# A change to a kernel

A Trainium2 kernel in Tile. Each change is traced through the code before it is run; then its result is given, and at the end why.

## The inputs

The reference program's inputs, by name, type and shape:

~~~text
x: float32 [1, 256, 256, 128]
L0_conv_ln_scale: float32 [128]
L0_conv_ln_bias: float32 [128]
L0_conv_Wq: float32 [128, 128]
L0_conv_Wk: float32 [128, 128]
L0_conv_Wv: float32 [128, 128]
L0_conv_Wb: float32 [128, 4]
L0_conv_Wg: float32 [128, 128]
L0_conv_Wo: float32 [128, 128]
L1_conv_Wf: float32 [128, 128]
L1_conv_bf: float32 [128]
L1_conv_Wi: float32 [128, 128]
L1_conv_bi: float32 [128]
L1_conv_Wd: float32 [128, 128]
L1_conv_bd: float32 [128]
L1_conv_A_real: float32 [64, 7, 7]
L1_conv_A_imag: float32 [64, 7, 7]
L1_conv_B_real: float32 [64, 7, 7]
L1_conv_B_imag: float32 [64, 7, 7]
L2_conv_ln_in_w: float32 [128]
L2_conv_ln_in_b: float32 [128]
L2_conv_p_in_w: float32 [256, 128]
L2_conv_g_in_w: float32 [256, 128]
L2_conv_ln_out_w: float32 [128]
L2_conv_ln_out_b: float32 [128]
L2_conv_p_out_w: float32 [128, 128]
L2_conv_g_out_w: float32 [128, 128]
L3_conv_kernel: float32 [3, 3, 128, 128]
L3_conv_bias: float32 [128]
L3_conv_W: float32 [128, 128]
~~~

## The kernel

This version passes the check below. Parts that the changes do not touch are left out, as marked.

~~~python
import math
from contextlib import ExitStack
import numpy as np
import concourse.bass as bass
from concourse import mybir
from concourse._compat import with_exitstack
F32 = mybir.dt.float32
AF = mybir.ActivationFunctionType
ALU = mybir.AluOpType
AX = mybir.AxisListType
PSUM = bass.MemoryType.PSUM
DRAM = bass.MemoryType.DRAM
NOSYNC = mybir.DependencyInfo(mybir.DependencyClass.NoSync, mybir.DependencyReason.DATA)
P = 128
N = 256
NPIX = N * N
NCH = NPIX // 512
NH, HD = 4, 32
KS = 7
HC = P // 2
# ... lines 21 to 24 left out
class Kernel:
# ... lines 26 to 41 left out
    def mm(self, out, lhsT, rhs, start=True, stop=True):
        return self.nc.tensor.matmul(out, lhsT, rhs, start=start, stop=stop)
# ... lines 44 to 55 left out
    def group_affine(self, pool, psum, stats, group, tag, whole=False, shift=None, mv=None, busy=8):
# ... lines 57 to 59 left out
        pin = self.tc.keep_in_program_order
        pm = psum.tile([P, 2], F32, name=f"pm{tag}", tag="gn")
        self.keep_busy(psum, busy)
        pin(self.mm(pm[:, 0:1], group, mv[:, 0:1]))
# ... lines 64 to 69 left out
        nc.vector.scalar_tensor_tensor(v, d, d, mv[:, 1:2], ALU.mult, ALU.add)
        pv = psum.tile([P, 2], F32, name=f"pv{tag}", tag="gn")
        pin(self.mm(pv[:, 0:1], group, v))
# ... lines 73 to 77 left out
        nc.vector.scalar_tensor_tensor(ab[:, 1:2], mg, -1.0, ab[:, 0:1], ALU.mult, ALU.mult)
# ... lines 79 to 81 left out
    def mean_variance(self, pool, stats, tag, shift):
        nc = self.nc
        mv = pool.tile([P, 2], F32, name=f"mv{tag}")
        if shift is None:
# ... lines 86 to 88 left out
            nc.vector.scalar_tensor_tensor(mv, last, 0.125, e8, ALU.mult, ALU.add)
            nc.vector.tensor_tensor(dd[:, 0:1], e[:, 0:1], last[:, 0:1], ALU.subtract)
            nc.vector.scalar_tensor_tensor(dd[:, 1:2], dd[:, 0:1], 7 / 64, dd[:, 0:1], ALU.mult, ALU.mult)
            nc.vector.tensor_tensor(mv[:, 1:2], mv[:, 1:2], dd[:, 1:2], ALU.add)
        else:
            nc.vector.tensor_reduce(mv, stats, AX.X, ALU.add)
            nc.vector.tensor_scalar_mul(mv, mv, 1.0 / NPIX)
            e = pool.tile([P, 2], F32, name=f"me{tag}")
            nc.vector.tensor_tensor(e[:, 0:1], mv[:, 0:1], shift, ALU.add)
            nc.vector.tensor_tensor(e[:, 1:2], e[:, 0:1], e[:, 0:1], ALU.mult)
            nc.vector.tensor_tensor(mv[:, 1:2], mv[:, 1:2], e[:, 1:2], ALU.subtract)
        return mv
    def early_statistics(self, stats, tag):
        nc, pin = self.nc, self.tc.keep_in_program_order
        e, e8 = self.early[tag]
        pin(nc.vector.bn_aggr(e, stats[:, :NCH * 7 // 8]))
        pin(nc.vector.tensor_scalar_mul(e8, e, 0.875))
# ... lines 106 to 113 left out
    def layer_norm(self, out, src, lc, cb, work, psum, key):
# ... lines 115 to 125 left out
        nc.vector.scalar_tensor_tensor(out, zc, cb, rs, ALU.add, ALU.mult)
# ... lines 127 to 134 left out
    def kernel_rows(self, sp, ps, HD_):
        nc, I = self.nc, self.i
# ... lines 137 to 143 left out
        pin = lambda f: lambda *a, **k: self.tc.keep_in_program_order(f(*a, **k))
        def spectrum(g):
# ... lines 146 to 149 left out
            for j in range(2):
                for k in range(4):
                    pin(self.mm)(ph[32 * k:32 * k + 32, j], ka[n][:, CG * k + g0 + j, :], tu)
            pin(nc.scalar.copy)(H[n][:, :, g0:g0 + 2].rearrange("q u c -> q c u"), ph)
# ... lines 154 to 157 left out
    def statistics(self, wp, weights, HD_, kept, src):
        nc, I = self.nc, self.i
        V = nc.vector
# ... lines 161 to 163 left out
        with ExitStack() as c:
# ... lines 165 to 170 left out
            ones = sp.tile([P, P], F32, name="ones0")
            V.memset(ones, 1.0)
            psh = ps.tile([P, 4, P], F32, name="psh", tag="ph", bufs=2)
            self.mm(psh[:, 0], ones[0:1], row)
# ... lines 175 to 177 left out
            pin = lambda f: lambda *a, **k: self.tc.keep_in_program_order(f(*a, **k))
            last, count = None, [0, 0]
            def add_up(*pair):
                for h in range(2):
                    for j, t in enumerate(pair):
                        if t is not None:
                            o = 64 * j + 32 * h
                            pin(self.mm)(acc[o:o + 32], ones[:, :32], t[:, h * 512:(h + 1) * 512],
# ... lines 186 to 189 left out
            for n, m in enumerate(order):
# ... lines 191 to 195 left out
                for b in range(2):
                    xs = io.tile([P, 1024], F32, name="xs")
                    pin(V.tensor_tensor)(xs.rearrange("p (t c) -> p t c", t=8), xin[:, b].rearrange("p (t c) -> p t c", t=8),
                                    sh.unsqueeze(1).to_broadcast([P, 8, P]), ALU.subtract)
                    sq = io.tile([P, 1024], F32, name="sqx")
                    pin(self.act)(sq, xs, AF.Square)
# ... lines 202 to 223 left out
            V.tensor_tensor(e, mv[:, 0:1], mv[:, 0:1], ALU.mult)
            V.tensor_tensor(mv[:, 1:2], mv[:, 1:2], e, ALU.subtract)
            V.tensor_tensor(mv[:, 0:1], mv[:, 0:1], shc, ALU.add)
        return mv, weights
    def attention_weights(self, wp):
        nc, tc, I = self.nc, self.tc, self.i
# ... lines 230 to 234 left out
        w, wb, raws = {}, {}, {nm: load(I["L0_conv_W" + nm], "raw" + nm) for nm in "qkvgb"}
# ... lines 236 to 238 left out
        with self.pool(name="awp", bufs=1, space=PSUM) as ps0:
            for nm, f in (("q", -1.0 / math.sqrt(HD)), ("k", 1.0), ("v", 1.0), ("g", 1.0), ("b", -1.0)):
                raw = raws[nm]
                m = raw.shape[1]
                pb = ps0.tile([P, 2], F32, name="pb" + nm, tag="gn")
                self.mm(pb[:m, 0:1], raw, lnb)
                wb[nm] = wp.tile([m, 1], F32, name="wb" + nm)
                nc.vector.tensor_scalar_mul(wb[nm], pb[:m, 0:1], 0.5 if nm == "g" else f)
                w[nm] = wp.tile([P, m], F32, name="w" + nm)
                nc.vector.tensor_scalar(w[nm], raw, lns, f, ALU.mult, ALU.mult)
# ... lines 249 to 251 left out
        for nm, f in (("q", -1.0 / math.sqrt(HD)), ("b", -1.0)):
            nc.vector.tensor_scalar_mul(w[nm], raws[nm], f)
        w.update((nm, raws[nm]) for nm in "kvg")
# ... lines 255 to 259 left out
        nc, I = self.nc, self.i
# ... lines 261 to 280 left out
    def attention(self, wp, later, xT, x1T, znT, biasD, HD_, stats1, shift1):
        nc, tc, I = self.nc, self.tc, self.i
        V = nc.vector
# ... lines 284 to 286 left out
        with ExitStack() as c:
# ... lines 288 to 310 left out
            pin = lambda f: lambda *a, **k: tc.keep_in_program_order(f(*a, **k))
            mm, act, tt, ts, copy = pin(self.mm), pin(self.act), pin(V.tensor_tensor), pin(V.tensor_scalar_add), pin(V.tensor_copy)
            transpose, acopy = pin(nc.tensor.transpose), pin(nc.scalar.copy)
# ... lines 314 to 348 left out
            def normalise(m):
# ... lines 350 to 353 left out
                for b in range(2):
                    z = zn[m][:, b * 1024:(b + 1) * 1024]
                    tt(z, zs[m, b], pr[b], ALU.mult)
                    nc.gpsimd.tensor_scalar(z, z, lns, lnb, ALU.mult, ALU.add)
# ... lines 358 to 397 left out
            with tc.If(flag > 0) as branch:
                self.attend_bounded(xT, x1T, znT, bias, first, w, wo, stats1, shift1)
            self.last = {}
            with branch.Else():
                self.attend_any(xT, x1T, znT, bias, w, wo, stats1, shift1)
            self.last = {}
    def bounded(self, wp, raws, w, wb, m32):
        nc, tc = self.nc, self.tc
        V = nc.vector
        with ExitStack() as c:
            sp = c.enter_context(self.pool(name="bd", bufs=1))
            ps = c.enter_context(self.pool(name="bdp", bufs=2, space=PSUM))
            wide = sp.tile([P, P], F32, name="wide")
            V.tensor_copy(wide.rearrange("c (h d) -> c h d", h=NH), w["b"].unsqueeze(2).to_broadcast([P, NH, HD]))
            bcol = {}
            sums = sp.tile([P, 8], F32, name="sums")
            junk = sp.tile([P, P], F32, name="junk")
            gram = {}
            for nm, t in (("q", w["q"]), ("k", w["k"]), ("g", w["g"]), ("b", wide)):
                pg = ps.tile([P, P], F32, name="gram" + nm, tag="bd")
                self.mm(pg, t, t)
                gram[nm] = sp.tile([P, P], F32, name="gr" + nm)
                V.tensor_copy(gram[nm], pg)
            V.tensor_tensor(junk, gram["q"], gram["k"], ALU.mult)
            V.tensor_tensor(junk, junk, m32, ALU.mult)
            V.tensor_reduce(sums[:, 0:1], junk, AX.X, ALU.add)
            for n, nm in ((1, "q"), (2, "k"), (5, "g"), (6, "b")):
                j2 = sp.tile([P, P], F32, name="j" + nm)
                V.tensor_tensor(j2, gram[nm], self.ident, ALU.mult)
                V.tensor_reduce(sums[:, n:n + 1], j2, AX.X, ALU.add)
            V.tensor_tensor(sums[:, 3:4], wb["q"], wb["q"], ALU.mult)
            V.tensor_tensor(sums[:, 4:5], wb["k"], wb["k"], ALU.mult)
            pb = ps.tile([P, P], F32, name="pbw", tag="bd")
            rawb = sp.tile([P, P], F32, name="rawb")
            V.tensor_copy(rawb.rearrange("c (h d) -> c h d", h=NH), raws["b"].unsqueeze(2).to_broadcast([P, NH, HD]))
            self.mm(pb[:, 0:1], rawb, self.lnb)
            cst = sp.tile([P, 2], F32, name="cst")
            V.tensor_copy(cst[:, 0:1], pb[:, 0:1])
            V.tensor_copy(cst[:, 1:2], wb["g"])
            c2 = sp.tile([P, 2], F32, name="c2")
            V.tensor_tensor(c2, cst, cst, ALU.mult)
            ph = ps.tile([P, P], F32, name="phs", tag="bd")[:, :5]
            self.mm(ph, m32, sums[:, 0:5])
            hs = sp.tile([P, 5], F32, name="hs5")
            V.tensor_copy(hs, ph)
            t = sp.tile([P, 8], F32, name="terms")
            V.tensor_scalar_mul(t[:, 0:1], hs[:, 0:1], float(P * P))
            V.tensor_tensor(t[:, 1:2], hs[:, 1:2], hs[:, 4:5], ALU.mult)
            V.tensor_tensor(t[:, 2:3], hs[:, 2:3], hs[:, 3:4], ALU.mult)
            V.tensor_scalar_mul(t[:, 1:3], t[:, 1:3], float(P))
            V.tensor_tensor(t[:, 3:4], hs[:, 3:4], hs[:, 4:5], ALU.mult)
            V.tensor_scalar_mul(t[:, 4:6], sums[:, 5:7], float(P))
            V.tensor_copy(t[:, 6:8], c2)
            self.chain("table", self.act(t, t, AF.Sqrt))
            tot = sp.tile([P, 1], F32, name="tot")
            V.tensor_reduce(tot, t, AX.X, ALU.add)
            pt = ps.tile([P, P], F32, name="ptot", tag="bd")[:1]
            nc.tensor.transpose(pt, tot, self.ident)
            top = sp.tile([1, 2], F32, name="top")
            V.tensor_reduce(top[:, 0:1], pt, AX.X, ALU.max)
            V.tensor_scalar(top[:, 1:2], top[:, 0:1], 30.0, 0.0, ALU.is_lt, ALU.add)
            fl = wp.tile([1, 1], mybir.dt.int32, name="flag")
            V.tensor_copy(fl, top[:, 1:2])
            return fl
    def attend_bounded(self, xT, x1T, znT, bias, first, w, wo, stats1, shift1):
        nc, tc = self.nc, self.tc
        V = nc.vector
        with ExitStack() as c:
            cp = c.enter_context(self.pool(name="f0", bufs=1))
            tab = nc.scalar.preload_act_table_set(LN_EXP)
            def act(*a, **k):
                ins = self.act(*a, **k)
                tc.add_manual_dep(ins.ins, tab.ins.name, NOSYNC, reason="table")
                return ins
            ones = cp.tile([P, HD], F32, name="ones")
            V.memset(ones, 1.0)
            bT = cp.tile([P, NH, 2, N], F32, name="bT")
            io = c.enter_context(self.pool(name="f2", bufs=2))
            pj = c.enter_context(self.pool(name="f3", bufs=3))
            hp = c.enter_context(self.pool(name="f4", bufs=2))
# ... lines 478 to 484 stand in the diff
                if m not in loaded:
                    cols = slice(m * 1024, m * 1024 + 1024)
                    zn = io.tile([P, 1024], F32, name="zn2")
                    nc.sync.dma_start(zn, znT[:, cols])
                    xr = io.tile([P, 1024], F32, name="xr", bufs=3)
                    nc.sync.dma_start(xr, xT[:, cols])
                    loaded[m] = zn, xr
                s = slice((rp % 2) * 512, (rp % 2) * 512 + 512)
                return tuple(x[:, s] for x in loaded[m])
            def project(rp, nm):
                if rp >= N // 2:
                    return
                z = chunk(rp)[0]
                o = pj.tile([P, 4, P] if nm == "v" else [P, 512], F32, name="t" + nm)
                if nm == "v":
                    pv = ps.tile([P, 4, P], F32, name="ppv", tag="pj")
                    for ch in range(4):
                        mm(pv[:, ch, :], z[:, ch * P:(ch + 1) * P], w["v"])
                    act_i(o, pv, AF.Identity)
                else:
                    pp = ps.tile([P, 512], F32, name="pp" + nm, tag="pj")
                    mm(pp, w[nm], z)
                    if nm == "g":
                        act_t(o, pp, AF.Exp, scale=-1.0)
                    else:
                        act_i(o, pp, AF.Identity)
                t[rp, nm] = o
            def score(i):
                if i >= N:
                    return
                q, k, r = t[i // 2, "q"], t[i // 2, "k"], i % 2
                sc = [ps.tile([P, 2, 2, N], F32, name="sc", tag="sc") for _ in range(2)]
                for kc in range(2):
                    for h in range(NH):
                        hs = slice(h * HD, (h + 1) * HD)
                        mm(sc[h // 2][:, h % 2, kc, :], k[hs, r * N + kc * P:r * N + (kc + 1) * P],
                                q[hs, r * N:(r + 1) * N])
                for p2 in range(2):
                    e[i, p2] = sc[p2]
            def biased(i, p2):
                if i < N:
                    if not p2:
                        es[i] = hp.tile([P, NH, 2, N], F32, name="e", bufs=4)
                    hs = slice(2 * p2, 2 * p2 + 2)
                    tt(es[i][:, hs], e[i, p2], bT[:, hs], ALU.add)
            def exponent(i, p2):
                if i < N:
                    x = es[i][:, 2 * p2:2 * p2 + 2]
# ... lines 533 to 553 stand in the diff
                    act_t(dn[rp], dn[rp], AF.Exp, scale=-1.0)
# ... lines 555 to 561 stand in the diff
                xr = chunk(rp)[1]
                if rp % 2 == 0:
# ... lines 564 to 570 stand in the diff
                    nc.gpsimd.dma_start(x1T[:, (rp - 1) * 512:(rp + 1) * 512], x1)
            def squares(rp):
                if rp >= 0:
                    junk = hp.tile([P, 512], F32, name="junk", bufs=1)
                    s = slice((rp % 2) * 512, (rp % 2) * 512 + 512)
                    act_t(junk, x1s[rp // 2][:, s], AF.Square, bias=shift1, accum_out=stats1[:, 1, rp:rp + 1])
            for rp in range(2):
                for nm in "qkgv":
                    project(rp, nm)
            for h in range(0, NH, 2):
                pt = ps.tile([P, 2, 2, 2, P], F32, name="pbt", tag="sc")
                for k in range(2):
                    for jc in range(2):
                        for kc in range(2):
                            tc.keep_in_program_order(
                                nc.tensor.transpose(pt[:, k, kc, jc, :], bias[:, jc, h + k, kc * P:(kc + 1) * P], self.ident))
                tc.keep_in_program_order(
                    V.tensor_copy(bT[:, h:h + 2].rearrange("p h k j -> p (h k j)"), pt.rearrange("p h k a j -> p (h k a j)")))
            for i in range(2):
                score(i)
                for p2 in range(2):
                    biased(i, p2)
# ... lines 593 to 610 stand in the diff
                for p2 in range(2):
                    biased(b + 2, p2)
                    exponent(b + 2, p2)
                values(rp)
                gated(rp)
            rp = N // 2 - 1
            inverse(rp - 1)
            fold(N - 2)
            fold(N - 1)
            divide(rp - 1)
            values(rp)
            gated(rp)
            output(rp - 1)
            inverse(rp)
            squares(rp - 1)
            divide(rp)
            output(rp)
            squares(rp)
    def attend_any(self, xT, x1T, znT, bias, w, wo, stats1, shift1):
        nc, tc = self.nc, self.tc
        with ExitStack() as c:
            io = c.enter_context(self.pool(name="a2", bufs=2))
            pj = c.enter_context(self.pool(name="a2w", bufs=2))
            hp = c.enter_context(self.pool(name="a2h", bufs=4))
            cp = c.enter_context(self.pool(name="g0", bufs=1))
            parts = cp.tile([P, N // 2, 6], F32, name="parts")
            mv, m2 = cp.tile([P, 2], F32, name="mvany"), cp.tile([P, 1], F32, name="m2any")
            ps = c.enter_context(self.pool(name="a2s", bufs=2, space=PSUM))
            with tc.For_i(0, N // 2) as rp:
                zn = io.tile([P, 512], F32, name="zn2")
                nc.sync.dma_start(zn, znT[:, bass.ds(rp * 512, 512)])
                xr = io.tile([P, 512], F32, name="xr")
                nc.sync.dma_start(xr, xT[:, bass.ds(rp * 512, 512)])
                x1 = io.tile([P, 512], F32, name="x1")
                self.attend(rp, zn, xr, x1, w, wo["h"], bias, pj, hp, ps, parts)
                nc.sync.dma_start(x1T[:, bass.ds(rp * 512, 512)], x1)
            V = nc.vector
            V.bn_aggr(mv, parts)
            V.tensor_tensor(m2, mv[:, 0:1], shift1, ALU.add)
            V.scalar_tensor_tensor(mv[:, 1:2], m2, m2, mv[:, 1:2], ALU.mult, ALU.add)
            V.memset(stats1, 0.0)
            V.tensor_scalar_mul(stats1[:, :, 0], mv, float(NPIX))
    def attend(self, rp, zn, xr, x1, w, wo, bias, pj, hp, ps, stats1):
        nc = self.nc
        z = zn
        proj = {}
        for nm in ("q", "k", "g"):
            pp = ps.tile([P, 512], F32, name="pp" + nm, tag="pj")
            self.mm(pp, w[nm], z)
            t = pj.tile([P, 512], F32, name="t" + nm)
            if nm == "q":
                nc.scalar.copy(t, pp)
            elif nm == "k":
                nc.vector.tensor_copy(t, pp)
            else:
                self.act(t, pp, AF.Tanh, scale=0.5)
                nc.vector.tensor_scalar_add(t, t, 1.0)
            proj[nm] = t
        pv = ps.tile([P, 4, P], F32, name="ppv", tag="pj")
        for ch in range(4):
            self.mm(pv[:, ch, :], z[:, ch * P:(ch + 1) * P], w["v"])
        v = pj.tile([P, 4, P], F32, name="tv")
        nc.scalar.copy(v, pv)
        q, k = proj["q"], proj["k"]
        po = ps.tile([P, 2, N], F32, name="po", tag="po", bufs=1)
        for r in range(2):
            for h in range(NH):
                hs = slice(h * HD, (h + 1) * HD)
                sc = ps.tile([P, 2, N], F32, name="sc", tag="sc", bufs=3)
                for jc in range(2):
                    c0 = r * N + jc * P
                    self.mm(sc[:, jc, :], q[hs, c0:c0 + P], k[hs, r * N:(r + 1) * N])
                st = hp.tile([P, 2, N], F32, name="st")
                nc.vector.tensor_tensor(st, sc, bias[:, :, h, :], ALU.add)
                nm = hp.tile([P, 2], F32, name="nm")
                nc.vector.tensor_reduce(nm, st, AX.X, ALU.min)
                su = hp.tile([P, 2], F32, name="su")
                for jc in range(2):
                    self.act(st[:, jc, :], st[:, jc, :], AF.Exp, bias=nm[:, jc:jc + 1], scale=-1.0,
                             accum_out=su[:, jc:jc + 1])
# ... lines 691 to 695 left out
                for kc in range(2):
                    for jc in range(2):
                        self.mm(pe[:, kc, jc * P:(jc + 1) * P], st[:, jc, kc * P:(kc + 1) * P], dg[:, jc, :])
                at = hp.tile([P, 2, N], F32, name="at")
# ... lines 700 to 703 left out
                for kc in range(2):
                    self.mm(po[hs, r, :], v[:, 2 * r + kc, hs], at[:, kc, :], start=kc == 0, stop=kc == 1)
        og = pj.tile([P, 512], F32, name="og")
        nc.vector.tensor_tensor(og, po.rearrange("c r j -> c (r j)"), proj["g"], ALU.mult)
        px = ps.tile([P, 512], F32, name="px", tag="pj")
        self.mm(px, wo, og)
        nc.vector.tensor_tensor(x1, px, xr, ALU.add)
        nc.vector.bn_stats(stats1[:, bass.ds(rp, 1), :].rearrange("p a b -> p (a b)"), x1)
    def recurrence(self, x1T, x2T, HD_, stats1, shift1, stats2, shift2):
        nc, tc, I = self.nc, self.tc, self.i
        V = nc.vector
        MUL, ADD, SUB, MAX = ALU.mult, ALU.add, ALU.subtract, ALU.max
        NB = N // 4
        with ExitStack() as c:
# ... lines 718 to 723 left out
            with self.pool(name="rwp", bufs=2, space=PSUM) as ps0:
# ... lines 725 to 732 left out
                for g, add in (("f", 2.0), ("i", 0.0), ("d", 0.0)):
                    raw, b0 = W["W" + g], W["b" + g]
                    pb = ps0.tile([P, 2], F32, name="rpb" + g, tag="gn")
                    for half in range(2):
                        hs = slice(half * HC, (half + 1) * HC)
                        for ri in range(2):
                            self.mm(pb[hs, ri:ri + 1], raw[:, ri * HC:(ri + 1) * HC], ab[:, 1:2])
                    gb[g] = wp.tile([P, 2], F32, name="gb" + g)
                    V.scalar_tensor_tensor(gb[g], b0, add, pb, ADD, ADD)
# ... lines 742 to 749 left out
            pin = tc.keep_in_program_order
            tables = {AF.Ln: LN_EXP, AF.Exp: LN_EXP, AF.Sigmoid: SIGMOID}
            current = [None]
            def act(out, in_, func, **kw):
                want = tables.get(func)
                if want not in (None, current[0]):
                    pin(nc.scalar.preload_act_table_set(want))
                    current[0] = want
                return pin(self.act(out, in_, func, **kw))
            def load(b):
# ... lines 760 to 766 left out
                d["hs"] = self.first_rows if b == 0 else self.row_transforms(io.tile([P, 2, HC], F32, name="hs"), HD_, b)
# ... lines 768 to 773 left out
            def tt(out, a, b_, op):
                pin(V.tensor_tensor(out, a, b_, op))
            def stt(out, a, k, b_, op0, op1):
                pin(V.scalar_tensor_tensor(out, a, k, b_, op0, op1))
            def gate(d, g):
                z = d["z" + g] = ps.tile([P, 2, 512], F32, name="z" + g, tag="z")
                for ri in range(2):
                    for half in range(2):
                        pin(self.mm(z[half * HC:(half + 1) * HC, ri, :], gw[g][:, ri * HC:(ri + 1) * HC],
                                    d["xf"][:, half * 512:(half + 1) * 512]))
            def spectrum(d, n, name):
                z = d[name] = ps.tile([P, 2, 2, N], F32, name=name, tag="z")
                for r in range(2):
                    o = slice(64 * n + 32 * r, 64 * n + 32 * r + 2 * KS)
                    pin(self.mm(z[:, r].rearrange("p i v -> p (i v)"), d["hs"][o].rearrange("q h c -> q (h c)"), ev[o]))
            def total(d, name, pairs):
                n = len(pairs)
                z = d[name] = ps.tile([P, n, 512], F32, name=name, tag="y" if n == 2 else "s", bufs=1 if n == 2 else 2)
                for i, terms in enumerate(pairs):
                    for k, (m, t) in enumerate(terms):
                        pin(self.mm(z[:, i], m, t, start=k == 0, stop=k == len(terms) - 1))
# ... lines 795 to 812 left out
            def q(d): stt(wide(d, "q", 2), d["ex"], -1.0, d["az"], MUL, MAX)
            def sg(d): act(d["mag"], d["mag"], AF.Sigmoid)
            def s(d): tt(thin(d, "s"), d["mag"], d["inv"], MUL)
# ... lines 816 to 820 left out
            def A(d):
                sb = d["s"].rearrange("p (r v) -> p r v", v=N).unsqueeze(2).to_broadcast([P, 2, 2, N])
                tt(rows(wide(d, "A", 2)), rows(d["ar"]), sb, MUL)
            def A2(d): act(wide(d, "A2"), d["A"], AF.Square)
            def pa(d): total(d, "pa", [[(self.ident, d["A2"][:, 0]), (self.ident, d["A2"][:, 1])]])
            def ff(d): tt(thin(d, "ff"), d["f"][:, 0], d["f"][:, 1], MUL)
            def pf(d): tt(thin(d, "fs"), d["f"][:, 0], d["f"][:, 1], ADD)
            def t(d): tt(thin(d, "t", 2), d["fs"], d["A"][:, 0], MUL)
            def d_(d): tt(thin(d, "d", 2), d["pa"][:, 0], d["ff"], MUL)
            def D_(d): stt(thin(d, "D", 2), d["d"], 1.0, d["t"], ADD, SUB)
# ... lines 831 to 835 left out
            def bx_part(d, i): tt(rows(wide(d, f"p{i}")), d["zb"][:, :, i:i + 1, :].to_broadcast([P, 2, 2, N]), rows(d["xn"]), MUL)
# ... lines 837 to 839 left out
            def qg(d): tt(d["q"], d["q"], d["ig"], MUL)
            def v(d): stt(wide(d, "v", 2), d["q"], 0.1, d["bx"], MUL, MUL)
            def tq2(d): squared(d, "tq2", "t")
            def dn2(d): squared(d, "dn2", "d")
            def tr2(d): stt(thin(d, "tr2"), d["d"], -2.0, d["tq2"], MUL, ADD)
            def u2(d): tt(thin(d, "u2"), d["t"], d["tr2"], MUL)
            def tq4(d): squared(d, "tq4", "tr2")
            def dn4(d): squared(d, "dn4", "dn2")
            def tr4(d): stt(thin(d, "tr4"), d["dn2"], -2.0, d["tq4"], MUL, ADD)
            def u4(d): tt(thin(d, "u4"), d["u2"], d["tr4"], MUL)
            def tq8(d): squared(d, "tq8", "tr4")
            def dn8(d): squared(d, "dn8", "dn4")
            def tr8(d): stt(thin(d, "tr8"), d["dn4"], -2.0, d["tq8"], MUL, ADD)
            def u8(d): tt(thin(d, "u8", 2), d["u4"], d["tr8"], MUL)
            def tq16(d): squared(d, "tq16", "tr8")
            def tr16(d): stt(thin(d, "tr16"), d["dn8"], -2.0, d["tq16"], MUL, ADD)
            def xa(d): stt(thin(d, "g", 2), d["t"], -2.0, d["u8"], ADD, MUL)
            def xb(d): tt(d["g"], d["g"], d["tr16"], SUB)
            def lD(d): act(d["D"], d["D"], AF.Ln)
            def eD(d): act(d["D"], d["D"], AF.Exp, bias=math.log(0.5), scale=-1.0)
            def be(d): stt(d["g"], d["g"], 2.0, d["D"], ADD, MUL)
            def e_(d): stt(d["t"], d["t"], -1.0, d["g"], ADD, MUL)
            def al(d): tt(d["t"], d["u8"], d["t"], SUB)
            def y0(d): tt(wide(d, "y0"), d["A"], both(d["v"][:, 0]), MUL)
            def y1(d): tt(wide(d, "y1"), d["A"], both(d["v"][:, 1]), MUL)
            def av(d): real_and_imaginary(d, "av", d["y0"], d["y1"])
            def yf(d): tt(wide(d, "yf"), d["av"], d["f"], MUL)
            def t1(d): tt(wide(d, "t1"), both(d["t"]), d["v"], MUL)
            def yb(d): tt(d["yf"], d["yf"], both(d["g"]), MUL)
            def pox(d):
                d["po"] = ps.tile([P, 2, 512], F32, name="po", tag="y", bufs=1)
                for half in range(2):
                    pin(self.mm(d["po"][:, half], self.ident, d["xf"][:, half * 512:(half + 1) * 512], stop=False))
            def ordered(d, t, stop):
                for half in range(2):
                    hs = slice(half * HC, (half + 1) * HC)
                    for ri in range(2):
                        pin(self.mm(d["po"][ri * HC:(ri + 1) * HC, half], self.ident[hs, hs], t[hs, ri], start=False, stop=stop))
# ... lines 878 to 884 left out
            def bn(d):
# ... lines 886 to 889 left out
            order = (
# ... lines 891 to 895 left out
                (bx, 1), (tq8, 1), (ig, 1), (tr8, 1), (qg, 1), (bn, 2), (u8, 1), (tq16, 1), (v, 1), (xa, 1), (y1, 1),
# ... lines 897 to 906 left out
    def triangle(self, x2T, x3T, znT, prodD, stats2, shift2, stats3, prepare):
        nc, tc, I = self.nc, self.tc, self.i
        V = nc.vector
        NB, G, CQ = NPIX // 1024, 4, P // 4
        pin = lambda f: lambda *a, **k: tc.keep_in_program_order(f(*a, **k))
        mm, act, copy = pin(self.mm), pin(self.act), pin(nc.scalar.copy)
        tt, ts, stt, bn = pin(V.tensor_tensor), pin(V.tensor_scalar), pin(V.scalar_tensor_tensor), pin(V.bn_stats)
        table, add = pin(nc.scalar.preload_act_table_set), pin(V.tensor_scalar_add)
        flat = lambda t: t.rearrange("p k n -> p (k n)")
        MUL, ADD = ALU.mult, ALU.add
        with ExitStack() as c:
# ... lines 918 to 954 left out
            with ExitStack() as c1:
# ... lines 956 to 963 left out
                def centre(m, b):
# ... lines 965 to 971 left out
                    add(zs[m, b], zc, cb)
# ... lines 973 to 982 left out
                for m in range(NB // 2):
# ... lines 984 to 991 left out
                    for b in range(2):
                        z = zn[:, b * 1024:(b + 1) * 1024]
                        tt(z, zs[m, b], pr[b], MUL)
                        nc.gpsimd.tensor_scalar(z, z, lnw, lnb, MUL, ADD)
                    nc.gpsimd.dma_start(znT[:, m * 2048:(m + 1) * 2048], zn)
            with ExitStack() as c1:
# ... lines 998 to 1002 left out
                for g in range(G):
                    for b in range(NB):
# ... lines 1005 to 1014 left out
                        tt(LR[:, :, :, :, 2 * b:2 * b + 2].rearrange("p a k f x -> p x (a k) f"),
                           rows(z[:, :, 2 * CQ:]), rows(sg), MUL)
                    for d in range(CQ):
                        po = ps.tile([P, 2, 2, P], F32, name="po")
                        for a in range(2):
                            for kc in range(2):
                                mm(po[:, a], LR[:, a, kc, d, :], LR[:, :, kc, CQ + d, :], start=kc == 0, stop=kc == 1)
# ... lines 1022 to 1028 left out
            with ExitStack() as c1:
# ... lines 1030 to 1056 left out
                def stats(h):
                    for k in range(2):
                        o = h * 1024 + k * 512
                        bn(stats3[:, 4 * p + 2 * h + k, :], x3[:, o:o + 512])
# ... lines 1061 to 1074 left out
                for p in range(NB // 2):
# ... lines 1076 to 1078 left out
                    hs = [slice(h * 1024, (h + 1) * 1024) for h in range(2)]
# ... lines 1080 to 1083 left out
                    for h in range(2):
                        on.append(work.tile([P, 1024], F32, name="on"))
                        tt(on[h], d["zs"][h], pr[h], MUL)
# ... lines 1087 to 1094 left out
                    gate = lambda h: stt(ga[h], py[h], wbo, ga[h], ADD, MUL)
# ... lines 1096 to 1098 left out
                    for h in range(2):
                        if last:
                            gate(h)
                        tt(x3[:, hs[h]], ga[h], d["xin"][:, hs[h]], ADD)
# ... lines 1103 to 1109 left out
    def transformed_taps(self, late, kt, wd, bv):
# ... lines 1111 to 1114 left out
        V = nc.vector
        MUL, ADD, SUB = ALU.mult, ALU.add, ALU.subtract
# ... lines 1117 to 1144 left out
    def convolution(self, x3T, stats3, late):
        nc, tc, I = self.nc, self.tc, self.i
        V, G = nc.vector, nc.gpsimd
        MUL, ADD, SUB = ALU.mult, ALU.add, ALU.subtract
# ... lines 1149 to 1270 left out
    def run(self, ctx):
# ... lines 1272 to 1283 left out
        HD_ = dram.tile([2, 2 * KS, 4, N, HC // 4], F32, name="HD")
# ... lines 1285 to 1300 left out
def constants():
# ... lines 1302 to 1309 left out
    a = {"c_ident": eye, "c_center": eye - 1.0 / P, "c_mean": np.full((P, P), 1.0 / P), "c_group4": g4,
         "c_rows": rows, "c_cols": cols,
         "c_block32": c[:, None] // HD == c[None, :] // HD}
# ... lines 1313 to 1348 left out
~~~

## The check

Each version is built for the chip and then run in the instruction-level simulator with its race detector on. The run must end, and the outputs must be finite and agree with the reference within bounds. A version can fail by a data race, a semaphore race, a deadlock, NaN or inf, wrong values, a read of memory that it has not written, or a refusal by the build. The simulator fills memory that was never written with NaN and refuses most reads of bytes that still belong to an earlier tile. Tile gives a tile its slot at its first write; tiles of one tag take their slots in the order in which the code first writes them, while other ready work may be reordered; a deadlock over slots is found when the kernel is built. The race detector takes semaphore waits and drains, with what follows from them, as order. Queue order serves between TensorE's matmuls and transposes, except in the row-tile case below; on another engine it does not order a compute instruction's write after an earlier compute instruction's read, whatever the distance. It also counts as data races, when nothing orders them, two engines on one PSUM bank and 32-partition quadrant, reads included; two matmuls from different row tiles of one tiling mode into one bank and quadrant; and two Pool instructions in which different Q7 cores both read or both write the same 16 partitions, the cores being counted from each operand's start partition. A wait on an engine's compute instruction covers its earlier compute instructions. Most reads of SBUF or PSUM bytes last written under another tensor's name are refused, padding included.

## Change 1, to the kernel above

~~~diff
--- before.py
+++ after.py
@@ -478,7 +478,7 @@
             ps = c.enter_context(self.pool(name="f5", bufs=2, space=PSUM))
             pin = lambda f: lambda *a, **k: tc.keep_in_program_order(f(*a, **k))
             mm, act_t, act_i = pin(self.mm), pin(act), pin(self.act)
-            tt, stt, bn = pin(V.tensor_tensor), pin(V.scalar_tensor_tensor), pin(V.bn_stats)
+            tt, stt, add = pin(V.tensor_tensor), pin(V.scalar_tensor_tensor), pin(nc.gpsimd.tensor_tensor)
             loaded, t, e, es, ks, nd, dn, og, x1s = {0: first}, {}, {}, {}, {}, {}, {}, {}, {}
             def chunk(rp):
                 m = rp // 2
@@ -533,21 +533,22 @@
                     act_t(x, x, AF.Exp, scale=-1.0)
             def fold(i):
                 x = ks[i] = hp.tile([P, NH, N], F32, name="ks")
-                tt(x, es[i][:, :, 0], es[i][:, :, 1], ALU.add)
+                add(x, es[i][:, :, 0], es[i][:, :, 1], ALU.add)
             def values(rp):
                 v = t[rp, "v"]
-                nd[rp] = ps.tile([P, 2, 2, N], F32, name="nd", **({"tag": "sc"} if rp == N // 2 - 1 else {"bufs": 1}))
+                nd[rp] = [ps.tile([P, 2, N], F32, name=f"nd{r}", tag=f"nd{r}", bufs=1) for r in range(2)]
                 for r in range(2):
                     i = 2 * rp + r
                     for kc in range(2):
                         for h in range(NH):
                             hs = slice(h * HD, (h + 1) * HD)
-                            mm(nd[rp][hs, r, 0], v[:, 2 * r + kc, hs], es[i][:, h, kc], start=kc == 0, stop=kc == 1)
+                            mm(nd[rp][r][hs, 0], v[:, 2 * r + kc, hs], es[i][:, h, kc], start=kc == 0, stop=kc == 1)
                     for h in range(NH):
-                        mm(nd[rp][h * HD:(h + 1) * HD, r, 1], ones, ks[i][:, h])
+                        mm(nd[rp][r][h * HD:(h + 1) * HD, 1], ones, ks[i][:, h])
             def gated(rp):
                 d = dn[rp] = hp.tile([P, 2, N], F32, name="dn")
-                stt(d, t[rp, "g"].rearrange("p (r n) -> p r n", r=2), 1.0, nd[rp][:, :, 1], ALU.add, ALU.mult)
+                for r in range(2):
+                    stt(d[:, r], t[rp, "g"][:, r * N:(r + 1) * N], 1.0, nd[rp][r][:, 1], ALU.add, ALU.mult)
             def inverse(rp):
                 if rp >= 0:
                     act_t(dn[rp], dn[rp], AF.Ln)
@@ -555,7 +556,8 @@
             def divide(rp):
                 if rp >= 0:
                     og[rp] = pj.tile([P, 512], F32, name="og")
-                    tt(og[rp].rearrange("p (r n) -> p r n", r=2), nd[rp][:, :, 0], dn[rp], ALU.mult)
+                    for r in range(2):
+                        tt(og[rp][:, r * N:(r + 1) * N], nd[rp][r][:, 0], dn[rp][:, r], ALU.mult)
             def output(rp):
                 if rp < 0:
                     return
@@ -564,7 +566,7 @@
                     x1s[rp // 2] = io.tile([P, 1024], F32, name="x1")
                 x1 = x1s[rp // 2]
                 s = slice((rp % 2) * 512, (rp % 2) * 512 + 512)
-                px = ps.tile([P, 512], F32, name="px", tag="pj")
+                px = ps.tile([P, 512], F32, name="px", **({"tag": "nd1", "bufs": 1} if rp < N // 2 - 2 else {"tag": "pj"}))
                 mm(px, wo["f"], og[rp])
                 stt(x1[:, s], px, 1.0, xr, ALU.mult, ALU.add, accum_out=stats1[:, 0, rp:rp + 1])
                 if rp % 2 == 1:
@@ -593,18 +595,19 @@
                     exponent(i, p2)
             for rp in range(N // 2 - 1):
                 a, b = 2 * rp, 2 * rp + 1
+                fold(a)
+                fold(b)
                 score(a + 2)
                 inverse(rp - 1)
                 biased(a + 2, 0)
+                divide(rp - 1)
                 biased(a + 2, 1)
-                divide(rp - 1)
                 for nm in "qkvg":
+                    if nm == "v":
+                        output(rp - 1)
                     if nm == "g":
                         exponent(a + 2, 0)
                     project(rp + 2, nm)
-                fold(a)
-                fold(b)
-                output(rp - 1)
                 score(b + 2)
                 exponent(a + 2, 1)
                 squares(rp - 1)
~~~

### Trace

1. The hunks, in order.
- H1: `bn` is dropped; `add` is `nc.gpsimd.tensor_tensor`, pinned.
- H2a: `fold` moves to GpSimd; it reads `es[i]` (tag `e`, bufs 4) and writes `ks` (pool `f4`, bufs 2).
- H2b: `nd[rp]` becomes two [P,2,N] PSUM tiles, tags `nd0` and `nd1`, bufs 1. The last trip no longer uses tag `sc`.
- H2c: `gated` becomes two `stt`, one per r.
- H3: `divide` becomes two `tt`, one per r.
- H4: `px` takes tag `nd1` for rp < 126, else `pj`.
- H5: in the loop, `fold(a)` and `fold(b)` go to the top, `divide(rp-1)` goes before `biased(a+2,1)`, and `output(rp-1)` goes before `project(rp+2,"v")`. The epilogue is unchanged.

2. H1. No printed line of `attend_bounded` uses `bn`; `output` uses `stt` with `accum_out`. The name is free.

3. PSUM space. [P,2,256] fp32 is 2048 bytes per partition, one bank. `sc` is [P,2,2,256], 4096 bytes, 2 banks × 2 bufs = 4. `pj` is 1 bank × 2 = 2. `nd0` is 1 and `nd1` is 1, with `px` [P,512] also 2048 bytes. The total is 8 banks, 16384 bytes, the same as the old 4 + 2 + 2. It fits exactly.

4. Legality of the GpSimd `fold`. `es[i]` and `ks` are both tiles of `hp`, in SBUF, so no PSUM operand reaches GpSimd. Output [P,4,256] and inputs `es[i][:, :, 0]`, `es[i][:, :, 1]` agree in shape. All operands start at partition 0 over 128 partitions, so core k handles partitions 16k to 16k+15 in both `fold(a)` and `fold(b)`. No 16 partitions are shared by different cores.

5. Are `es[a]` and `es[b]` complete at the top of the trip? For rp = 0 the prologue runs `biased` and `exponent` for i = 0, 1 and both p2. For rp = 50 (a = 100, b = 101), trip 49 ran `exponent(100,0)`, `exponent(100,1)` and, at its end, `exponent(101,p2)`. Tile orders these reads after the ScalarE writes. `ks` slots: ks[100] and ks[101] reuse those of ks[98] and ks[99], read by `values(49)`, which precedes in program order. Four `es` tiles are live (100 to 103) in 4 slots, and es[98], es[99] were last read in trip 49.

6. Accumulation bits in `nd[rp][r]`. kc = 0 with start clears bank × quadrant h, kc = 1 adds, and then `mm(nd[rp][r][h*HD:(h+1)*HD, 1], ones, ...)` starts again after the first group is complete. The Trainium skill, page "PSUM — Partial Sum Buffer", states that a first matmul clears bits only, not data. Columns 0 to 255 keep their sums. All of these matmuls contract over 128 partitions, so they share one row tile.

7. Tag `nd1` in the loop, one slot. First-write order: trip 0 writes nd1(0). Trip 1 runs `divide(0)`, the last reader of nd1(0), then `output(0)` writes px(0), the `stt` reads it, and `values(1)` writes nd1(1). A middle trip repeats this: `divide(49)`, px(49), nd1(50). The last loop trip is rp = 126: `output(125)` has 125 < 126 and takes `nd1`, then `values(126)` writes nd1(126). Every release precedes the next first write in program order. `divide` still follows `inverse(rp-1)`, so `dn` is inverted when read.

8. `sc` slots with `divide(rp-1)` placed before `biased(a+2,1)`. `score(a+2)` needs the slots freed by `biased(b,p2)` of the previous trip. `divide` waits on `inverse` on ScalarE, which waits on `gated(rp-1)`, an earlier VectorE instruction. No cycle forms here.

9. `pj` slots. In trip rp the order is ppq, ppk, ppv, ppg, each evacuated by the `act` that follows it. `og` has 3 slots and one or two are live. `xr` of `chunk(rp-1)` has bufs 3: at rp = 50, `project(52,"q")` loads m = 26 while m = 24 is still read by `output(49)` and m = 25 is live. That makes three tiles in three slots.

10. Epilogue, rp = 127: `inverse(126)`, `fold(254)`, `fold(255)`, `divide(126)`, `values(127)`. Does `values(127)` lack a slot now that the `sc` tag is gone? nd0(126) and nd1(126) are last read by `divide(rp - 1)`, which stands before `values(rp)`. Both slots free up in time. `output(126)` comes after `values(127)` while nd1(127) is live until `divide(127)`. On tag `nd1` this would form a cycle only if `divide(127)` depended on it, but 126 < 126 is false, so px(126) takes `pj`. So does px(127). In trip 126, `project(128, ...)` returns early and `pj` is free. ks[254] and ks[255] wait on `values(126)`, which is earlier.

11. Indices in `gated` and `divide`. `t[rp,"g"][:, r*256:(r+1)*256]` is [P,256], as is `nd[rp][r][:, 1]`. This is the same pairing as the old `"p (r n) -> p r n"` view with `nd[rp][:, :, 1]`. Both halves of `dn` and `og` are written before `inverse` and `mm(px, wo["f"], og[rp])` read them whole. Each VectorE instruction has one PSUM input.

12. Bank sharing between px and nd1. px(rp-1) is wholly written by one start matmul over 128 partitions × 512 columns before the `stt` reads it under its own name. nd1(rp) has both halves written in all four quadrants before `gated`. TensorE's write into the shared slot waits for the release, which depends on the VectorE readers. `gated`'s read of `nd[rp][0]` may overlap TensorE writing `nd[rp][1]`, which is a different tile in a different bank.

13. Neighbours on GpSimd. The `x1T` store `nc.gpsimd.dma_start` for odd rp now shares the queue with `fold`. The store of `output(rp-1)` waits on the VectorE `stt` of trip rp, and the folds of trip rp+1 come after it in program order. If the unpinned store is placed later, it still depends only on earlier work. The Trainium skill, page "SBUF — State Buffer", says a VectorE instruction with two SBUF inputs and a GpSimd reader of SBUF block each other on the shared port, which costs time only. The waits of the old VectorE `fold` are regenerated as cross-engine waits from the tile accesses. `keep_in_program_order` and `self.act` are not printed.

14. Weighing. No fault was found in space, slot order, initialisation or indexing, and the arithmetic is the same fp32 add on another engine. The riskiest new access is px on the single `nd1` slot. It is closed by `divide(rp - 1)` preceding `output(rp - 1)` in the loop and by `rp < N // 2 - 2` sending the last two outputs to `pj`. The forecast is a pass.

Verdict before the run: it passes the check (chance of passing: 85 in 100).

### Result

The version passed the check. It also gave the right result on a Trainium2 chip.

## Why change 1 passed

A near version deadlocked:

~~~text
DeadlockException: Deadlock detected!
Tile px_15520 (needed by I-15521, InstMatmult from kernel.py::43) is waiting for a slot of tag 'nd1' of pool 'f5' (bufs=1); all of that tag's slots are held by nd1_15491.
If the tiles on a line above must be live at the same time, raise bufs= for their tag or give some of them another tag.
  line 1348, in kernel: with tile.TileContext(nc) as tc:
~~~

From that version to this one:

~~~diff
--- before.py
+++ after.py
@@ -567,5 +567,5 @@
                 x1 = x1s[rp // 2]
                 s = slice((rp % 2) * 512, (rp % 2) * 512 + 512)
-                px = ps.tile([P, 512], F32, name="px", tag="nd1", bufs=1)
+                px = ps.tile([P, 512], F32, name="px", **({"tag": "nd1", "bufs": 1} if rp < N // 2 - 2 else {"tag": "pj"}))
                 mm(px, wo["f"], og[rp])
                 stt(x1[:, s], px, 1.0, xr, ALU.mult, ALU.add, accum_out=stats1[:, 0, rp:rp + 1])
~~~

The tightest place is tag `nd1` of pool `f5`. It has one slot, shared by `nd[rp][1]` and `px`. The pool fills all 8 PSUM banks (`sc` 4, `pj` 2, `nd0` 1, `nd1` 1), so there is no room for a second slot.

The deciding rule is Tile's slot rule, echoed by the message: a tile gets its slot at its first write, and only after the holder's last reader.

In the loop the order is safe. `divide(rp - 1)` is the last reader of nd1(rp-1), `output(rp - 1)` writes and reads `px`, and then `values(rp)` writes nd1(rp).

The epilogue reverses this. `values(127)` stands before `output(126)`, and nd1(127) is last read by `divide(127)`. Pinned program order puts `divide(127)` behind the `stt` that reads px(126).

The near version wrote `tag="nd1", bufs=1` for every `px`. Its message shows `px_15520` waiting for `nd1`, held by `nd1_15491`. The differing line moves only px(126) and px(127), and of these only px(126) directly follows an `nd1` tile on the tag, so the pair is px(126) and nd1(127). The build found the cycle, so no program reached a chip.

The condition `rp < N // 2 - 2` sends px(126) and px(127) to `pj`. That tag is idle by then, since `project` returns for rp ≥ 128. The body of `keep_in_program_order` is not printed.

The trace in hindsight. Step 10 decided it: `output(126)` follows `values(127)` while nd1(127) lives until `divide(127)`, and "126 < 126 is false" sends px(126) to `pj`. It left the cycle on `nd1` conditional ("only if `divide(127)` depended on it"); the near version's deadlock settles that the cycle forms. Steps 7, 8, 10 and 13 rest on the unprinted `keep_in_program_order` and `self.act`.

To carry over. When a tile is moved onto a one-slot tag shared with another tile, check in the loop, and separately in the epilogue, that the holder's last reader comes before the newcomer's first write. An epilogue often orders the stages differently.
